# A change to a kernel

A Trainium2 kernel in raw Bass. Each change is traced through the code before it is run; then its result is given, and at the end why.

## The inputs

From the reference program:

~~~python
kernel_name = 'mk_macaron_d2_jaxref_r8_c3f962'
~~~

The reference program's inputs, by name, type and shape:

~~~text
L0_attn_x: float32 [16, 256, 128]
L0_attn_norm1_w: float32 [128]
L0_attn_Wx: float32 [128, 128]
L0_attn_Wy: float32 [128, 128]
L0_attn_conv_w: float32 [4, 128]
L0_attn_conv_b: float32 [128]
L0_attn_Wi: float32 [128, 128]
L0_attn_Wa: float32 [128, 128]
L0_attn_lam: float32 [128]
L0_attn_Wo: float32 [128, 128]
L0_attn_norm2_w: float32 [128]
L0_attn_Wg: float32 [128, 512]
L0_attn_Wu: float32 [128, 512]
L0_attn_Wd: float32 [512, 128]
L0_ffn_weight_q: int8 [128, 128]
L0_ffn_weight_scale: float32 [128]
L0_ffn_bias: float32 [128]
L1_attn_Wq: float32 [128, 128]
L1_attn_bq: float32 [128]
L1_attn_Wk: float32 [128, 128]
L1_attn_bk: float32 [128]
L1_attn_Wv: float32 [128, 128]
L1_attn_bv: float32 [128]
L1_attn_Wg: float32 [128, 128]
L1_attn_bg: float32 [128]
L1_attn_Wo: float32 [128, 128]
L1_attn_bo: float32 [128]
L1_ffn_Wg_s: float32 [256, 128]
L1_ffn_Wu_s: float32 [256, 128]
L1_ffn_Wd_s: float32 [128, 256]
L1_ffn_Wg: float32 [8, 256, 128]
L1_ffn_Wu: float32 [8, 256, 128]
L1_ffn_Wd: float32 [8, 128, 256]
L1_ffn_Wr: float32 [8, 128]
L1_ffn_rb: float32 [8]
~~~

## The kernel

This version passes the check below. Parts that the changes do not touch are left out, as marked.

~~~python
from contextlib import ExitStack
import concourse.bass as bass
from concourse import mybir
ALU = mybir.AluOpType
ACT = mybir.ActivationFunctionType
AX = mybir.AxisListType
F32 = mybir.dt.float32
BF16 = mybir.dt.bfloat16
I32 = mybir.dt.int32
U8 = mybir.dt.uint8
P = 128
B, S, D = 16, 256, 128
TOKENS = B * S
GROUP = 512
TILES = GROUP // P
GROUPS = TOKENS // GROUP
PAIRS = GROUPS // 2
SEQS = GROUP // S
HID = 512
HJ = HID // P
TAPS = 4
PAD = TAPS - 1
E_ROUTED, E_ALL, INNER = 8, 9, 256
IJ = INNER // P
SHARED = E_ROUTED
TOP_K = 2
NT = TOP_K * TOKENS // P + E_ROUTED
REGION = TOKENS + P
BLK = 8
OUT_RING = 4
NB = NT // BLK
ROW = D + 1
LEVELS = 7
LN_EPS, RMS_EPS, Q_EPS = 1e-5, 1e-6, 1e-6
MAGIC = 1.5 * 2.0 ** 23
C_CONST = 8.0
N1W, CW0, CB, LAM, N2W, BQ, BK, BG = 0, 1, 5, 6, 7, 8, 9, 10
NCOLS = 11
R_WS, R_QB, R_BV, R_BO, R_RB = 0, P, 2 * P, 3 * P, 4 * P
# ... lines 40 to 46 stand in the diff
    with ExitStack() as ctx:
        def sb(name, shape, dt=F32):
            return ctx.enter_context(nc.sbuf_tensor(name, shape, dt))
        def sem(name):
            return ctx.enter_context(nc.semaphore(name))
        ctx.enter_context(nc.allow_low_precision(reason="whole numbers below 2^24"))
        x = sb("x", [P, PAIRS, 2, GROUP])
        score = sb("score", [P, PAIRS, 2, TOP_K * TILES])
        carry = [sb(f"carry{h}", [P, E_ROUTED]) for h in range(2)]
        cnt = sb("cnt", [P, E_ROUTED])
        tl = sb("tl", [P, 4, E_ROUTED])
        tiles_e = sb("tiles_e", [P, E_ROUTED])
        cum = sb("cum", [P, E_ROUTED])
        padidx = sb("padidx", [P, E_ROUTED], I32)
        cmp = sb("cmp", [P, NT, E_ROUTED])
        cmpt = sb("cmpt", [P, NT, E_ROUTED])
        etabf = sb("etabf", [P, NT])
        stab = sb("stab", [P, NT])
        rtabf = sb("rtabf", [P, NT])
        etab = sb("etab", [P, NB, BLK], I32)
        rtab = sb("rtab", [P, NB, BLK], I32)
        zero_col = sb("zero_col", [P, 1])
        scratch2 = [sb(f"scratch2{h}", [P, 1]) for h in range(2)]
        ones8 = sb("ones8", [P, E_ROUTED])
        ones_bf = sb("ones_bf", [P, P], BF16)
        before_bf = sb("before_bf", [P, P], BF16)
        wq_int = sb("wq_int", [P, P, 2], I32)
        wq = sb("wq", [P, P], BF16)
        cols = sb("cols", [P, NCOLS])
        rows = sb("rows", [P, NROWS])
        w_sq = sb("w_sq", [P, 5, P])
        w_gu = sb("w_gu", [P, 2, HID])
        w_dn = sb("w_dn", [P, HJ, P])
        a_sq = sb("a_sq", [P, 5, P])
        e_gu = sb("e_gu", [P, E_ALL, 2, INNER])
        e_dn = sb("e_dn", [P, E_ALL, IJ, P])
        w_r = sb("w_r", [P, E_ROUTED])
        consts = sb("consts", [P, NCONST])
        ident = consts[:, K_ID:K_ID + P]
        ident_bf = sb("ident_bf", [P, P], BF16)
# ... lines 87 to 92 stand in the diff
        wgu_n = sb("wgu_n", [P, 2, HID])
        half_ws = sb("half_ws", [P, TILES, P])
        half_qb = sb("half_qb", [P, TILES, P])
        sp = sb("sp", [P, 4])
        decay = sb("decay", [P, 1])
        def two(name, shape, dt=F32):
            return [sb(f"{name}{h}", shape, dt) for h in range(2)]
        stats = two("stats", [P, 2, TILES, 6])
        msum = two("msum", [P, 2, TILES])
        mdif = two("mdif", [P, 2, TILES])
        m2 = two("m2", [P, 2, TILES])
        mean = two("mean", [P, 2, TILES])
        var = two("var", [P, 2, TILES])
        ve = two("ve", [P, 2, TILES])
        rstd = two("rstd", [P, 2, TILES])
        xn = two("xn", [P, TILES, ROW])
        xt = two("xt", [P, GROUP])
        amax = two("amax", [P, TILES])
        qs = two("qs", [P, TILES])
        qinv = two("qinv", [P, TILES])
        qt = two("qt", [P, TILES, P])
        qi = two("qi", [P, TILES, P], BF16)
        qit = two("qit", [P, GROUP], BF16)
        r2 = sb("r2", [P, 2, TILES])
# ... lines 117 to 120 left out
        bufA = two("bufA", [P, GROUP])
        bufB = two("bufB", [P, GROUP])
        bufC = two("bufC", [P, GROUP])
        bufD = two("bufD", [P, GROUP])
        bufE = two("bufE", [P, GROUP])
        h1 = two("h1", [P, TILES, P])
        ss = two("ss", [P, TILES])
        gate = two("gate", [P, HJ, GROUP])
        hid = two("hid", [P, HJ, GROUP])
        masks_wide = hid[0][:, :, :].rearrange("p j c -> p (j c)").bitcast(I32)
        at = two("at", [P, GROUP])
        across = two("across", [P, SEQS, P])
        tseg = two("tseg", [P, GROUP])
        tseg2 = two("tseg2", [P, GROUP // 2])
        probs = two("probs", [P, TILES, E_ROUTED])
        gt = [h1[h][:, 0:2, :].rearrange("p a (b e j) -> p (a b) e j", b=2, e=E_ROUTED) for h in range(2)]
        eq = [h1[h][:, 2:4, :].rearrange("p a (b e j) -> p (a b) e j", b=2, e=E_ROUTED) for h in range(2)]
        gxt = [xc[h][:, :, :].rearrange("p b s -> p (b s)") for h in range(2)]
        rank = two("rank", [P, TILES, E_ROUTED])
        chosen = two("chosen", [P, TILES, E_ROUTED], BF16)
        slot = two("slot", [P, TILES, E_ROUTED])
        slotf = two("slotf", [P, TOP_K, TILES, E_ROUTED])
        scoref = two("scoref", [P, TOP_K, TILES, E_ROUTED])
        sidx = two("sidx", [P, TOP_K * TILES], I32)
# ... lines 145 to 150 stand in the diff
        tdst = [sb(f"tdst{k}", [P, 1], I32) for k in range(BLK)]
        tout = [sb(f"tout{k}", [P, P]) for k in range(OUT_RING)]
        tint = two("tint", [P, P])
        tsil = two("tsil", [P, INNER])
        thid = two("thid", [P, INNER])
        thidt = two("thidt", [P, IJ, P])
        bank = [ctx.enter_context(nc.psum_tensor(f"bank{i}", [P, GROUP], F32)) for i in range(8)]
        def pb(h, k):
            return bank[4 * h + k]
        def gb(h, k):
            return bank[4 * h + k]
        def rb(h, k):
            return bank[4 * h + 2 + k]
        s_first = sem("s_first")
        s_load = sem("s_load")
        s_load2 = sem("s_load2")
        s_act_sp = sem("s_act_sp")
        s_const = sem("s_const")
        s_pool_const = sem("s_pool_const")
        s_act_const = sem("s_act_const")
        s_stats = [sem(f"s_stats{u}") for u in range(2)]
        s_mom = [sem(f"s_mom{u}") for u in range(2)]; s_mean = [sem(f"s_mean{u}") for u in range(2)]
        s_mv = [sem(f"s_mv{u}") for u in range(2)]
        s_ve = [sem(f"s_ve{u}") for u in range(2)]
        s_rstd = [sem(f"s_rstd{u}") for u in range(2)]
        s_xn = [sem(f"s_xn{u}") for u in range(2)]
        s_xq = sem("s_xq"); s_xl = sem("s_xl"); s_x = sem("s_x")
        s_xtr = [sem(f"s_xtr{u}") for u in range(2)]
        s_xt = [sem(f"s_xt{u}") for u in range(2)]
        s_root = [sem(f"s_root{u}") for u in range(2)]
        s_amax = sem("s_amax"); s_qs = sem("s_qs"); s_qinv = sem("s_qinv"); s_qmul = sem("s_qmul")
        s_qclip = sem("s_qclip"); s_qi = sem("s_qi"); s_qtr = sem("s_qtr"); s_qit = sem("s_qit")
        s_qy = sem("s_qy"); s_qz = sem("s_qz"); s_qxb = sem("s_qxb")
        s_xb = sem("s_xb"); s_xp = sem("s_xp"); s_ms = sem("s_ms"); s_r2 = sem("s_r2")
        s_t = sem("s_t"); s_ttr = sem("s_ttr"); s_tx = sem("s_tx")
        s_conv = sem("s_conv"); s_y = sem("s_y"); s_gates = sem("s_gates"); s_sig = sem("s_sig")
        s_a = sem("s_a"); s_a2 = sem("s_a2"); s_om = sem("s_om"); s_sq = sem("s_sq"); s_ix = sem("s_ix")
        s_b = sem("s_b"); s_scan = sem("s_scan"); s_yb = sem("s_yb"); s_hy = sem("s_hy")
        s_mix = sem("s_mix"); s_h1 = sem("s_h1"); s_ss = sem("s_ss"); s_s2a = sem("s_s2a"); s_s2 = sem("s_s2")
        s_u = sem("s_u"); s_utr = sem("s_utr"); s_ut = sem("s_ut"); s_fg = sem("s_fg"); s_fu = sem("s_fu")
        s_gelu = sem("s_gelu"); s_hid = sem("s_hid"); s_ffn = sem("s_ffn"); s_xh = sem("s_xh")
        s_qkp = sem("s_qkp"); s_qkc = sem("s_qkc"); s_gp = sem("s_gp"); s_v = sem("s_v"); s_qk = sem("s_qk"); s_vb = sem("s_vb")
        s_q0 = sem("s_q0"); s_lvl = sem("s_lvl"); s_upd = sem("s_upd")
        s_pred = sem("s_pred"); s_cross = sem("s_cross"); s_cc = sem("s_cc"); s_o = sem("s_o")
        s_oc = sem("s_oc"); s_op = sem("s_op"); s_xbo = sem("s_xbo"); s_dg = sem("s_dg")
# ... lines 196 to 202 stand in the diff
        s_sg = sem("s_sg"); s_su = sem("s_su"); s_silu = sem("s_silu"); s_sh = sem("s_sh"); s_sd = sem("s_sd")
        s_xsh = sem("s_xsh")
        s_add0 = sem("s_add0"); s_add1 = sem("s_add1")
        s_got = [sem(f"s_got{h}") for h in range(2)]
        s_in = [sem(f"s_in{k}") for k in range(BLK)]
        s_st = [sem(f"s_st{k}") for k in range(OUT_RING)]
        s_tt = sem("s_tt"); s_ttc = sem("s_ttc"); s_tgu = sem("s_tgu"); s_tsil = sem("s_tsil")
        s_thid = sem("s_thid"); s_tht = sem("s_tht"); s_thc = sem("s_thc"); s_tdn = sem("s_tdn")
        s_tyc = sem("s_tyc"); s_tdst = sem("s_tdst")
        s_out = sem("s_out")
        FIRST, LOADS = 5, 8
        SCAT = 16 * TOP_K * TILES
        XL_AHEAD = 2
        def xg(i, h):
            return x[:, i, h, :].rearrange("p (t d) -> p t d", t=TILES)
        def seqs(buf):
            return buf[:, :].rearrange("p (b s) -> p b s", b=SEQS)
        def n(i, h, ph=0):
            return 2 * i + (h + 1 + GROUPS * ph)
        def body(i, ph=0):
            return i + (1 + PAIRS * ph)
        def tile_mm(pe, ps, lhs, rhs, w=P):
            for t in range(TILES):
                m = pe.matmul(ps[:, t * w:(t + 1) * w], lhs[:, t * P:(t + 1) * P], rhs, start=True, stop=True)
# ... lines 227 to 231 left out
        def ln_stats(dve, i, u, ph):
# ... lines 233 to 245 left out
            dve.scalar_tensor_tensor(out=var[u][:, :, :], in0=m2[u][:, :, :], scalar=1.0 / D, in1=mdif[u][:, :, :],
# ... lines 247 to 260 left out
        def ln_apply(dve, i, u, ph, dst):
            for h in range(2):
                dve.wait_ge(s_rstd[u], n(i, h, ph))
                for t in range(TILES):
                    m = dve.tensor_scalar(dst[h][:, t, 0:D], xg(i, h)[:, t, :], mean[u][:, h, t:t + 1],
                                          rstd[u][:, h, t:t + 1], ALU.subtract, ALU.mult)
                m.then_inc(s_xn[u], 1)
        def xt_tensor(pe, i, u, ph, src, k, banks):
            for h in range(2):
                pe.wait_ge(s_xn[u], n(i, h, ph))
                transposes(pe, banks(h), src[h], ident).then_inc(s_xtr[u], 1)
        def xt_scalar(act, i, u, k, dst, banks):
            for h in range(2):
                act.wait_ge(s_xtr[u], n(i, h, k))
                act.activation(dst[h], banks(h)[:, :], ACT.Copy).then_inc(s_xt[u], 1)
        block = ctx.enter_context(nc.Block())
        def quant_ln_vector(dve, i, p):
            if p:
                dve.wait_ge(s_xl, (2 if isinstance(i, int) and i == 0 else GROUPS) + XL_AHEAD)
            ln_stats(dve, i, 0, p)
        def quant_apply_vector(dve, i, p):
            ln_apply(dve, i, 0, p, qxn)
        def quant_max_vector(dve, i, p):
            for h in range(2):
                dve.wait_ge(s_xn[0], n(i, h, p))
# ... lines 286 to 319 left out
        def quant_gpsimd(pool, i, p):
            for h in range(2):
                pool.wait_ge(s_xn[0], n(i, h, p))
# ... lines 323 to 330 left out
        def quant_scalar(act, i, p):
            for h in range(2):
                act.wait_ge(s_qtr, n(i, h, p))
                act.activation(qit[h][:, :], pb(h, 0)[:, 0:GROUP // 2].bitcast(BF16), ACT.Copy).then_inc(s_qit, 1)
# ... lines 335 to 338 left out
        def front_norm_vector(dve, i):
# ... lines 340 to 345 left out
            ln_apply(dve, i, 1, 0, xn)
# ... lines 347 to 375 left out
        def front_mixed_vector(dve, i):
            for h in range(2):
                dve.wait_ge(s_mix, n(i, h))
                dve.tensor_tensor(h1[h][:, :, :], xn[h][:, :, 0:D],
                                  pb(h, 1)[:, :].rearrange("p (t d) -> p t d", t=TILES), ALU.add).then_inc(s_h1, 1)
        def ffn_hidden_vector(dve, i, j):
            for h in range(2):
                dve.wait_ge(s_gelu, i * (2 * HJ) + (2 * j + h + 1))
                dve.wait_ge(s_fu, i * (2 * HJ) + (2 * j + h + 1))
                dve.tensor_tensor(hid[h][:, j, :], gate[h][:, j, :], pb(h, 3)[:, :], ALU.mult).then_inc(s_hid, 1)
# ... lines 386 to 437 left out
        def ffn_up_tensor(pe, i, j):
            for h in range(2):
                if j:
                    pe.wait_ge(s_gelu, i * (2 * HJ) + (2 * (j - 1) + h + 1))
                    pe.wait_ge(s_hid, i * (2 * HJ) + (2 * (j - 1) + h + 1))
# ... lines 443 to 447 left out
        def ffn_down_tensor(pe, i):
            for h in range(2):
                pe.wait_ge(s_hid, i * (2 * HJ) + (2 * (HJ - 1) + h + 1))
                for t in range(TILES):
                    for j in range(HJ):
                        m = pe.matmul(pb(h, 2)[:, t * P:(t + 1) * P], hid[h][:, j, t * P:(t + 1) * P],
                                      w_dn[:, j, :], start=(j == 0), stop=(j == HJ - 1))
                m.then_inc(s_ffn, 1)
        def front_in_scalar(act, i):
            for h in range(2):
                act.wait_ge(s_r2, n(i, h))
                act.wait_ge(s_xn[1], n(i, h))
                for t in range(TILES):
                    m = act.activation(tt[h][:, t, :], xn[h][:, t, 0:D], ACT.Copy, scale=r2[:, h, t:t + 1])
                m.then_inc(s_t, 1)
            for h in range(2):
                act.wait_ge(s_ttr, n(i, h))
                act.activation(xt[h][:, :], pb(h, 0)[:, :], ACT.Copy).then_inc(s_tx, 1)
            for h in range(2):
                act.wait_ge(s_xb, n(i, h))
                act.activation(xp[h][:, :, PAD:], seqs(pb(h, 1)), ACT.Copy)
# ... lines 469 to 484 left out
        def front_norm2_scalar(act, i):
            for h in range(2):
                act.wait_ge(s_h1, n(i, h))
                for t in range(TILES):
                    m = act.activation(bufD[h][:, t * P:(t + 1) * P], h1[h][:, t, :], ACT.Square, scale=float(D) ** -0.5,
                                       accum_out=ss[h][:, t:t + 1])
                m.then_inc(s_ss, 1)
            for h in range(2):
                act.wait_ge(s_s2, n(i, h))
                for t in range(TILES):
                    m = act.activation(tt[h][:, t, :], h1[h][:, t, :], ACT.Copy, scale=r2[:, h, t:t + 1])
                m.then_inc(s_u, 1)
            for h in range(2):
                act.wait_ge(s_utr, n(i, h))
                act.activation(ut[h], pb(h, 0)[:, :], ACT.Copy).then_inc(s_ut, 1)
        def ffn_scalar(act, i, j):
            for h in range(2):
                act.wait_ge(s_fg, i * (2 * HJ) + (2 * j + h + 1))
                act.activation(gate[h][:, j, :], pb(h, 2)[:, :], ACT.Gelu_apprx_tanh).then_inc(s_gelu, 1)
        def when(i, step, *rest):
            if i is not None:
                step(*rest[:1], i, *rest[1:])
# ... lines 507 to 557 left out
            quant_apply_vector(dve, q, 1)
            ffn_hidden_vector(dve, m, 1)
            quant_max_vector(dve, q, 1)
            quant_round_vector(dve, q, 1)
            ffn_hidden_vector(dve, m, 2)
            quant_clip_vector(dve, q, 1)
            ffn_hidden_vector(dve, m, 3)
            quant_add_vector(dve, q, 1)
            ffn_add_vector(dve, m)
        def ffn_quant_gpsimd(pool, m, q):
            ln_gpsimd(pool, q, 0, 1)
            quant_gpsimd(pool, q, 1)
        def ffn_quant_tensor(pe, m, q):
            for j in range(HJ):
                ffn_up_tensor(pe, m, j)
            quant_tensor(pe, q, 1)
            ffn_down_tensor(pe, m)
        def ffn_quant_scalar(act, m, q):
            for j in range(HJ):
                ffn_scalar(act, m, j)
            quant_scalar(act, q, 1)
        def in_three_steps(eng, body_of):
            body_of(eng, 1, 0, None)
            with eng.Fori(0, PAIRS - 2) as i:
# ... lines 582 to 595 stand in the diff
                dve.tensor_tensor(probs[h][:, :, :], rb(h, 1)[:, 0:TILES * E_ROUTED].rearrange("p (t e) -> p t e", t=TILES),
                                  rows[:, None, R_RB:R_RB + E_ROUTED].to_broadcast([P, TILES, E_ROUTED]),
                                  ALU.add).then_inc(s_rlb, 1)
        def route_rank_vector(dve, i, p):
            for h in range(2):
                dve.wait_ge(s_pr, n(i, h, p))
                pj = probs[h][:, :, None, :].to_broadcast([P, TILES, E_ROUTED, E_ROUTED])
                pe_ = probs[h][:, :, :, None].to_broadcast([P, TILES, E_ROUTED, E_ROUTED])
                dve.tensor_tensor(gt[h][:, :, :, :], pj, pe_, ALU.is_gt)
                dve.tensor_tensor(eq[h][:, :, :, :], pj, pe_, ALU.is_equal).then_inc(s_cmp, 1)
            for h in range(2):
                dve.wait_ge(s_cmp, n(i, h, p))
                dve.tensor_tensor(eq[h][:, :, :, :], eq[h][:, :, :, :],
                                  lower[:, None, :, :].to_broadcast([P, TILES, E_ROUTED, E_ROUTED]),
                                  ALU.mult).then_inc(s_cml, 1)
            for h in range(2):
                dve.wait_ge(s_cml, n(i, h, p))
                dve.tensor_tensor(gt[h][:, :, :, :], gt[h][:, :, :, :], eq[h][:, :, :, :], ALU.add).then_inc(s_cms, 1)
            for h in range(2):
                dve.wait_ge(s_cms, n(i, h, p))
                dve.tensor_reduce(rank[h][:, :, :], gt[h][:, :, :, :], AX.X, ALU.add).then_inc(s_rank, 1)
            for h in range(2):
                dve.wait_ge(s_rank, n(i, h, p))
                for r in range(TOP_K):
                    dve.tensor_scalar(first2[h][:, r, :, :], rank[h][:, :, :], float(r), None, ALU.is_equal)
                dve.tensor_scalar(chosen[h][:, :, :], rank[h][:, :, :], float(TOP_K), None, ALU.is_lt).then_inc(s_first2, 1)
        def route_rows_vector(dve, i, p):
            for h in range(2):
                dve.wait_ge(s_pref, n(i, h, p))
                dve.wait_ge(s_slot, 2 * i + (h + 1 + (GROUPS + 1) * p))
                pref = rb(h, 1)[:, 0:(TILES + 1) * E_ROUTED].rearrange("p (t e) -> p t e", e=E_ROUTED)
                dve.tensor_tensor(slot[h][:, :, :], pref[:, 0:TILES, :],
                                  carry[h][:, None, :].to_broadcast([P, TILES, E_ROUTED]), ALU.add)
                dve.tensor_tensor(carry[1 - h][:, :], carry[h][:, :], pref[:, TILES, :], ALU.add).then_inc(s_slot, 1)
            for h in range(2):
                dve.wait_ge(s_slot, 2 * i + (h + 2 + (GROUPS + 1) * p))
                bc = [P, TOP_K, TILES, E_ROUTED]
                dve.tensor_tensor(slotf[h][:, :, :, :], first2[h][:, :, :, :], slot[h][:, None, :, :].to_broadcast(bc), ALU.mult)
                for r in range(TOP_K):
                    m = dve.scalar_tensor_tensor(out=scoref[h][:, r, :, :], in0=first2[h][:, r, :, :], scalar=0.5,
                                                 in1=probs[h][:, :, :], op0=ALU.mult, op1=ALU.mult)
                m.then_inc(s_prod, 1)
            for h in range(2):
                dve.wait_ge(s_prod, n(i, h, p))
                dve.tensor_reduce(sidx[h][:, :], slotf[h][:, :, :, :].rearrange("p r t e -> p (r t) e"), AX.X, ALU.add)
                dve.tensor_reduce(score[:, i, h, :], scoref[h][:, :, :, :].rearrange("p r t e -> p (r t) e"),
                                  AX.X, ALU.add).then_inc(s_idx, 1)
        def shared_hidden_vector(dve, i, p, j):
            for h in range(2):
                dve.wait_ge(s_silu, 2 * IJ * i + (2 * j + h + 1 + GROUPS * IJ * p))
                dve.wait_ge(s_su, 2 * IJ * i + (2 * j + h + 1 + GROUPS * IJ * p))
                dve.tensor_tensor(hid[h][:, j, :], gate[h][:, j, :], rb(h, 1 - j)[:, :], ALU.mult).then_inc(s_sh, 1)
        def shared_add_vector(dve, i, p):
            for h in range(2):
                dve.wait_ge(s_sd, n(i, h, p))
                dve.scalar_tensor_tensor(out=x[:, i, h, :], in0=rb(h, 1)[:, :], scalar=0.5, in1=x[:, i, h, :],
                                         op0=ALU.mult, op1=ALU.add).then_inc(s_xsh, 1)
        def route_gpsimd(pool, i, p):
            for h in range(2):
                pool.wait_ge(s_idx, n(i, h, p))
                pool.wait_ge(s_xn2, n(i, h, p))
                pool.sem_inc(s_carry, 1)
                for r in range(TOP_K):
                    for t in range(TILES):
                        k = r * TILES + t
# ... lines 661 to 667 stand in the diff
        def shared_gate_tensor(pe, i, p, j, halves_of=(0, 1)):
            for h in halves_of:
                if j:
                    pe.wait_ge(s_silu, 2 * IJ * i + (2 * (j - 1) + h + 1 + GROUPS * IJ * p))
                pe.matmul(rb(h, 0)[:, :], e_gu[:, SHARED, 0, j * P:(j + 1) * P], xt[h][:, :],
                          start=True, stop=True).then_inc(s_sg, 1)
        def shared_up_tensor(pe, i, p, j, halves_of=(0, 1)):
            for h in halves_of:
                if j:
                    pe.wait_ge(s_silu, 2 * IJ * i + (2 * (IJ - 1) + h + 1 + GROUPS * IJ * p))
                else:
                    pe.wait_ge(s_slot, 2 * i + (h + 2 + (GROUPS + 1) * p))
                pe.matmul(rb(h, 1 - j)[:, :], e_gu[:, SHARED, 1, j * P:(j + 1) * P], xt[h][:, :],
                          start=True, stop=True).then_inc(s_su, 1)
        def route_counts_tensor(pe, i, p):
            for h in range(2):
                pe.wait_ge(s_first2, n(i, h, p))
                for t in range(TILES + 1):
                    dst = rb(h, 1)[:, t * E_ROUTED:(t + 1) * E_ROUTED]
                    for u in range(t):
                        m = pe.matmul(dst, ones_bf[:, :], chosen[h][:, u, :], start=(u == 0), stop=(u == t - 1 and t == TILES))
                    if t < TILES:
                        pe.matmul(dst, before_bf[:, :], chosen[h][:, t, :], start=(t == 0), stop=True)
                m.then_inc(s_pref, 1)
        def shared_down_tensor(pe, i, p, halves_of=(0, 1), tiles=range(TILES)):
            for h in halves_of:
                if tiles[0] == 0:
                    pe.wait_ge(s_sh, 2 * IJ * i + (2 * (IJ - 1) + h + 1 + GROUPS * IJ * p))
                for t in tiles:
                    for j in range(IJ):
                        m = pe.matmul(rb(h, 1)[:, t * P:(t + 1) * P], hid[h][:, j, t * P:(t + 1) * P],
                                      e_dn[:, SHARED, j, :], start=(j == 0), stop=(j == IJ - 1))
                if tiles[-1] == TILES - 1:
                    m.then_inc(s_sd, 1)
        def route_scalar(act, i, p):
            xt_scalar(act, i, 1, p, [xt[h][:, :] for h in range(2)], lambda h: rb(h, 0))
# ... lines 704 to 712 stand in the diff
                    act.wait_ge(s_sg, 2 * IJ * i + (2 * j + h + 1 + GROUPS * IJ * p))
                    act.activation(gate[h][:, j, :], rb(h, 0)[:, :], ACT.Silu).then_inc(s_silu, 1)
        TAB = 9
        def tables_vector(dve, p):
            k = [TAB * p]
            def done(ins):
                k[0] += 1
                ins.then_inc(s_tab, 1)
                dve.wait_ge(s_tab, k[0])
            def over_e(a, w):
                return a[:, None, :].to_broadcast([P, w, E_ROUTED])
            dve.wait_ge(s_slot, (GROUPS + 1) * (p + 1))
            done(dve.tensor_tensor(cnt[:, :], carry[0][:, :], region, ALU.subtract))
            dve.tensor_tensor(padidx[:, :], cnt[:, :], consts[:, K_PAD:K_PAD + E_ROUTED], ALU.add)
            done(dve.tensor_scalar(tl[:, 0, :], cnt[:, :], 1.0 / P, (P / 2 - 0.5) / P, ALU.mult, ALU.add))
            done(dve.tensor_scalar(tl[:, 1, :], tl[:, 0, :], MAGIC, None, ALU.add))
            done(dve.tensor_scalar(tiles_e[:, :], tl[:, 1, :], -MAGIC, None, ALU.add))
            done(dve.tensor_tensor_scan(cum[:, :], ones8[:, :], tiles_e[:, :], 0.0, ALU.mult, ALU.add))
            done(dve.tensor_tensor(cmp[:, :, :], consts[:, K_J:K_J + NT, None].to_broadcast([P, NT, E_ROUTED]),
                                   over_e(cum, NT), ALU.is_ge))
            dve.tensor_tensor(cmpt[:, :, :], cmp[:, :, :], over_e(tiles_e, NT), ALU.mult)
            dve.tensor_reduce(etab[:, :, :].rearrange("p a b -> p (a b)"), cmp[:, :, :], AX.X, ALU.add)
            done(dve.tensor_reduce(etabf[:, :], cmp[:, :, :], AX.X, ALU.add))
            dve.tensor_reduce(stab[:, :], cmpt[:, :, :], AX.X, ALU.add)
            done(dve.scalar_tensor_tensor(out=rtabf[:, :], in0=etabf[:, :], scalar=float(REGION),
                                          in1=consts[:, K_J128:K_J128 + NT], op0=ALU.mult, op1=ALU.add))
            done(dve.scalar_tensor_tensor(out=rtab[:, :, :].rearrange("p a b -> p (a b)"), in0=stab[:, :], scalar=-float(P),
                                          in1=rtabf[:, :], op0=ALU.mult, op1=ALU.add))
        away = consts[:, K_AWAY:]
        def padding_rows(pool, n):
            if n == 1:
                pool.wait_ge(s_zfill, 16 * E_ROUTED)
            for e in range(E_ROUTED):
                pool.memset(tin[e][:, 0:D], 0.0)
            for e in range(E_ROUTED):
                k = (E_ROUTED if n == 0 else 0) + e
                m = pool.tensor_tensor(tin[e][:, D:ROW], away[:, k:k + 1], zero_col[:, :], ALU.add)
# ... lines 750 to 758 left out
        def lag(i, k, d):
            b, kk = (i, k - d) if k >= d else (i - 1, k - d + BLK)
            if isinstance(i, int) and not 0 <= b < NB:
                return None
            return b, kk
        def step_value(eng, i, k, c):
            v = i * BLK + (k + c)
            return v if isinstance(v, int) else eng.snap(v)
# ... lines 767 to 776 left out
        def experts_sync(sp_, p):
            pad_sync(sp_, p)
            sp_.wait_ge(s_scat[0], SCAT * PAIRS * (p + 1))
            sp_.wait_ge(s_scat[1], SCAT * PAIRS * (p + 1))
            sp_.wait_ge(s_pad, 16 * E_ROUTED * (p + 1))
            sp_.wait_ge(s_tab, TAB * (p + 1))
            def block_of(i):
                for k in range(BLK):
                    if isinstance(i, int) and i >= NB:
                        continue
                    row = sp_.value_load(rtab[0:1, i, k:k + 1], min_val=0, max_val=E_ROUTED * REGION + (E_ROUTED - 1) * P)
                    if not (isinstance(i, int) and i == 0 and p == 0):
# ... lines 789 to 791 left out
        def experts_tensor(pe, p):
            pe.wait_ge(s_tab, TAB * (p + 1))
            pe.wait_ge(s_xsh, GROUPS * (p + 1))
            def block_of(i):
                loaded = i * 16 + 16 * (1 + NB * p)
                loaded = loaded if isinstance(i, int) else pe.snap(loaded)
# ... lines 798 to 802 left out
                for k in range(BLK):
                    v = step_value(pe, i, k, NT * p)
                    def transpose_in(b, kk):
                        pe.wait_ge(s_in[kk], loaded)
                        pe.transpose(bank[2 + kk % 2][:, 0:P], tin[kk][:, 0:D], ident).then_inc(s_tt, 1)
# ... lines 808 to 817 left out
                    def down(b, kk):
                        e = expert(b, kk)
                        pe.wait_ge(s_thc, v)
                        if isinstance(i, int) and i == NB:
# ... lines 822 to 828 left out
        def experts_scalar(act, p):
            def block_of(i):
                for k in range(BLK):
# ... lines 832 to 835 left out
                    def copy_hidden(b, kk):
                        act.wait_ge(s_tht, v)
                        act.activation(thidt[kk % 2][:, :, :], bank[4 + kk % 2][:, 0:INNER].rearrange("p (j c) -> p j c", j=IJ),
                                       ACT.Copy).then_inc(s_thc, 1)
                    stages(i, k, (1, silu), (2, copy_hidden))
            over_blocks(act, block_of)
        def experts_gpsimd(pool, p):
            def block_of(i):
                for k in range(BLK):
                    v = step_value(pool, i, k, NT * p + 1)
                    def store(b, kk):
                        pool.wait_ge(s_tyc, v)
                        pool.sem_inc(s_carry, 1)
# ... lines 849 to 853 left out
        def experts_vector(dve, p):
            def block_of(i):
                for k in range(BLK):
                    v = step_value(dve, i, k, NT * p + 1)
                    def copy_in(b, kk):
                        dve.wait_ge(s_tt, v)
                        dve.tensor_copy(tdst[kk][:, :], tin[kk][:, D:ROW]).then_inc(s_tdst, 1)
# ... lines 861 to 865 left out
                    def copy_out(b, kk):
                        dve.wait_ge(s_tdn, v)
                        turns = BLK // OUT_RING
                        if not (isinstance(b, int) and b == 0 and p == 0 and kk < OUT_RING):
# ... lines 870 to 876 left out
        def fetch_sync(sp_, i, p, after=None):
            for h in range(2):
                if after is not None:
                    sp_.wait_ge(s_add1, n(after, h, p))
                for r in range(TOP_K):
                    src = rows_done[r * TOKENS:(r + 1) * TOKENS, :].rearrange("(a h t p) d -> p a h t d", h=2, t=TILES, p=P)
                    sp_.dma_start(got[h][:, r * TILES:(r + 1) * TILES, :], src[:, i, h, :, :]).then_inc(s_got[h], 16)
        def combine_vector(dve, i, p):
            for h in range(2):
                for r in range(TOP_K):
                    if r == 0:
                        dve.wait_ge(s_got[h], 16 * TOP_K * (i + (1 + PAIRS * p)))
# ... lines 889 to 945 left out
        def gla_gpsimd(pool, i):
            for h in range(2):
                pool.wait_ge(s_xn[0], n(i, h, 2))
                pool.tensor_tensor(xg(i, h), xg(i, h), rows[:, None, R_BO:R_BO + P].to_broadcast([P, TILES, P]),
                                   ALU.add).then_inc(s_xbo, 1)
        def gla_in_tensor(pe, i):
            xt_tensor(pe, i, 0, 2, tt, 0, lambda h: gb(h, 0))
            for h in range(2):
                pe.wait_ge(s_xt[0], n(i, h))
                if not (isinstance(i, int) and i == 0):
# ... lines 956 to 1017 left out
        def gla_out_scalar(act, i):
            for h in range(2):
                act.wait_ge(s_cross, n(i, h))
                act.activation(across[h][:, :, :], gb(h, 1)[:, 0:SEQS * P].rearrange("p (b c) -> p b c", b=SEQS),
                               ACT.Copy).then_inc(s_cc, 1)
            for h in range(2):
                act.wait_ge(s_o, n(i, h))
                act.activation(bufE[h][:, :], gb(h, 0)[:, :], ACT.Copy).then_inc(s_oc, 1)
# ... lines 1026 to 1035 left out
            when(q, quant_max_vector, dve, 1)
            when(q, quant_round_vector, dve, 1)
            when(q, quant_clip_vector, dve, 1)
            when(r, route_bias_vector, dve, 0)
            when(r, route_rank_vector, dve, 0)
            when(r, route_rows_vector, dve, 0)
            when(q, quant_add_vector, dve, 1)
            for j in range(IJ):
                when(r, shared_hidden_vector, dve, 0, j)
            when(r, shared_add_vector, dve, 0)
        def quant_route_gpsimd(pool, q, r):
            when(q, quant_gpsimd, pool, 1)
            when(r, route_gpsimd, pool, 0)
        def quant_route_tensor(pe, q, r):
            when(r, route_logits_tensor, pe, 0)
            when(r, shared_gate_tensor, pe, 0, 0)
            when(q, quant_tensor, pe, 1)
            when(r, route_counts_tensor, pe, 0)
            when(r, shared_gate_tensor, pe, 0, 1)
            for j in range(IJ):
                when(r, shared_up_tensor, pe, 0, j)
            when(r, shared_down_tensor, pe, 0)
        def quant_route_scalar(act, q, r):
            when(q, ln_root_scalar, act, 0, 1)
# ... lines 1060 to 1065 stand in the diff
            gla_ln_vector(dve, i)
            ln_apply(dve, i, 0, 2, tt)
        def gla_ln_vector(dve, i):
            dve.wait_ge(s_add1, n(i, 1))
            dve.memset(scratch2[1][:, :], 0.0)
            ln_stats(dve, i, 0, 2)
        def gla_apply_vector(dve, i):
            ln_root_vector(dve, i, 0, PAIRS - 1)
            ln_apply(dve, i, 0, 2, tt)
        def routed_ln_vector(dve, i):
            gla_add_vector(dve, i)
            dve.wait_ge(s_x, n(i, 1))
            dve.memset(scratch2[0][:, :], 0.0)
            ln_stats(dve, i, 1, 2)
        def gla_route_vector(dve, g, r, c):
            when(c, combine_vector, dve, 0)
            when(r, routed_ln_vector, dve)
            when(c, gla_ln_vector, dve)
            when(r, route_apply_vector, dve, 1)
            when(g, gla_gates_vector, dve)
            when(r, route_bias_vector, dve, 1)
            when(g, gla_level_vector, dve, 0)
            when(r, route_rank_vector, dve, 1)
            when(g, gla_level_vector, dve, 1)
# ... lines 1090 to 1105 left out
            when(g, gla_in_tensor, pe)
            when(g, gla_in2_tensor, pe)
            when(g, gla_diagonal_tensor, pe)
            when(r, route_logits_tensor, pe, 1)
            first, last = range(TILES // 2), range(TILES // 2, TILES)
            for lv in range(LEVELS):
                for h in range(2):
                    when(g, gla_level_tensor, pe, lv, (h,))
                    if lv == 0:
                        when(r, shared_gate_tensor, pe, 1, 0, (h,))
                    elif lv == 2:
                        when(r, shared_gate_tensor, pe, 1, 1, (h,))
                    elif lv in (3, 4):
                        when(r, shared_up_tensor, pe, 1, lv - 3, (h,))
                    elif (lv, h) == (5, 1):
                        when(r, shared_down_tensor, pe, 1, (0,), first)
                    elif (lv, h) == (6, 0):
                        when(r, shared_down_tensor, pe, 1, (0,), last)
                    elif (lv, h) == (6, 1):
                        when(r, shared_down_tensor, pe, 1, (1,))
                if lv == 1:
                    when(r, route_counts_tensor, pe, 1)
        def gla_route_scalar(act, g, r, c):
            when(r, gla_out_scalar, act)
# ... lines 1130 to 1135 stand in the diff
            body_of(eng, 0, None, 1)
            with eng.Fori(0, PAIRS - 2) as i:
                body_of(eng, i + 1, i, i + 2)
            body_of(eng, PAIRS - 1, PAIRS - 2, None)
            body_of(eng, None, PAIRS - 1, None)
        def in_two_steps(eng, both, alone=0):
            for i in range(alone):
                both(eng, i + 1, i)
            with eng.Fori(alone, PAIRS - 1) as i:
                both(eng, i + 1, i)
            both(eng, None, PAIRS - 1)
        @block.sync
        def _(sp_):
            sp_.dma_start(x[:, 0, :, :], x_in[:, 0, :, :]).then_inc(s_first, 16)
            for dst, src in ((cols, cols_in), (rows, rows_in), (consts, consts_in)):
                sp_.dma_start(dst[:, :], src).then_inc(s_first, 16)
            sp_.dma_start(wq_int[:, :, :], wq64.bitcast(I32).rearrange("p (n w) -> p n w", w=2)).then_inc(s_first, 16)
            for g in range(1, PAIRS):
                sp_.dma_start(x[:, g, :, :], x_in[:, g, :, :]).then_inc(s_load, 16)
            sp_.dma_start(w_sq[:, :, :], l0_sq).then_inc(s_load, 16)
            sp_.dma_start(w_gu[:, :, :], l0_gu).then_inc(s_load, 16)
            sp_.dma_start(masks_wide, masks_in).then_inc(s_load, 16)
            sp_.dma_start(w_dn[:, :, :], l0_dn).then_inc(s_load, 16)
            sp_.dma_start(w_r[:, :], moe_r).then_inc(s_load, 16)
# ... lines 1160 to 1167 left out
            for p in range(2):
# ... lines 1169 to 1171 left out
                with sp_.Fori(0, PAIRS - 1) as i:
# ... lines 1173 to 1176 left out
            sp_.dma_start(out[:, PAIRS - 1, :, :], x[:, PAIRS - 1, :, :]).then_inc(s_out, 16)
            sp_.wait_ge(s_out, 16 * PAIRS)
        @block.vector
        def _(dve):
# ... lines 1181 to 1192 left out
            dve.tensor_copy(before_bf[:, :], consts[:, K_BEFORE:K_BEFORE + P]).then_inc(s_const, 1)
# ... lines 1194 to 1204 left out
            ffn_quant_vector(dve, PAIRS - 1, 0)
# ... lines 1206 to 1215 left out
            with dve.Fori(0, PAIRS) as i:
                combine_vector(dve, i, 1)
        @block.gpsimd
        def _(pool):
# ... lines 1220 to 1229 left out
            ffn_quant_gpsimd(pool, PAIRS - 1, 0)
# ... lines 1231 to 1238 left out
        def _(pe):
# ... lines 1240 to 1245 left out
            ffn_quant_tensor(pe, PAIRS - 1, 0)
# ... lines 1247 to 1252 left out
        def _(act):
# ... lines 1254 to 1264 left out
            ffn_quant_scalar(act, PAIRS - 1, 0)
# ... lines 1266 to 1268 left out
            experts_scalar(act, 1)
def kernel(**inputs):
    import numpy as np
    import concourse.bacc as bacc
    from concourse.bass_utils import run_bass_kernel_spmd as run
    v = {k: np.asarray(a) for k, a in inputs.items()}
    c = np.ascontiguousarray
    def across(*vectors):
        return c(np.broadcast_to(np.concatenate(vectors)[None, :], (P, sum(len(a) for a in vectors))))
    def tokens(a):
        return a.reshape(PAIRS, 2, TILES, P, D).transpose(3, 0, 1, 2, 4).reshape(P, PAIRS, 2, GROUP)
    gate_up = np.stack([np.concatenate([v["L1_ffn_Wg"], v["L1_ffn_Wg_s"][None]]),
                        np.concatenate([v["L1_ffn_Wu"], v["L1_ffn_Wu_s"][None]])], axis=1)
    down = np.concatenate([v["L1_ffn_Wd"], v["L1_ffn_Wd_s"][None]])
    row = np.arange(P)[:, None]
    levels = []
    for lv in range(LEVELS - 1):
        w = 1 << lv
        col = np.arange(64)[None, :] // w
        levels.append(np.tile((row // w == 2 * col), (1, TILES)))
    levels.append(np.tile(row == np.arange(P)[None, :], (1, TILES)))
    masks = np.concatenate(levels, axis=1).astype(np.int32)
    ee = np.arange(E_ROUTED)
    region = np.tile(ee * REGION, (P, 1))
    consts = np.concatenate([np.eye(P), row < np.arange(P)[None, :],
# ... lines 1294 to 1300 stand in the diff
        "wq64": v["L0_ffn_weight_q"].T.astype(np.int64),
        "cols_in": np.stack([v["L0_attn_norm1_w"], *v["L0_attn_conv_w"], v["L0_attn_conv_b"], v["L0_attn_lam"],
                             v["L0_attn_norm2_w"], v["L1_attn_bq"], v["L1_attn_bk"], v["L1_attn_bg"]], axis=1),
        "rows_in": across(v["L0_ffn_weight_scale"], v["L0_ffn_bias"], v["L1_attn_bv"], v["L1_attn_bo"], v["L1_ffn_rb"]),
        "l0_sq": np.stack([v["L0_attn_" + k] for k in ("Wx", "Wy", "Wi", "Wa", "Wo")], axis=1),
        "l0_gu": np.stack([v["L0_attn_Wg"], v["L0_attn_Wu"]], axis=1),
        "l0_dn": v["L0_attn_Wd"].reshape(HJ, P, D).transpose(1, 0, 2),
        "l1_sq": np.stack([v["L1_attn_" + k] for k in ("Wq", "Wk", "Wv", "Wg", "Wo")], axis=1),
        "moe_gu": gate_up.transpose(3, 0, 1, 2),
        "moe_dn": down.transpose(2, 0, 1).reshape(IJ, P, E_ALL, D).transpose(1, 2, 0, 3),
        "moe_r": v["L1_ffn_Wr"].T,
        "consts_in": consts,
        "masks_in": masks,
    }
    nc = bacc.Bacc("TRN2", target_bir_lowering=False, num_devices=1)
    args, feed = [], {}
    for name, a in arrays.items():
        feed[name] = c(a)
        args.append(nc.dram_tensor(name, a.shape, mybir.dt.from_np(a.dtype), kind="ExternalInput").ap())
    args.append(nc.dram_tensor("rows_by_expert", ((E_ROUTED + 1) * REGION, ROW), F32, kind="Internal").ap())
    args.append(nc.dram_tensor("rows_done", (TOP_K * TOKENS + 2 * E_ROUTED * P, D), F32, kind="Internal").ap())
    args.append(nc.dram_tensor("out", (P, PAIRS, 2, GROUP), F32, kind="ExternalOutput").ap())
    macaron_kernel(nc, *args)
    r = run(nc, [feed], core_ids=[0])
    got = r.results[0]["out"]
    return c(got.reshape(P, PAIRS, 2, TILES, D).transpose(1, 2, 3, 0, 4).reshape(B, S, D))
~~~

## The check

Each version is built for the chip and then run in the instruction-level simulator with its race detector on. The run must end, and the outputs must be finite and agree with the reference within bounds. A version can fail by a data race, a semaphore race, a deadlock, NaN or inf, wrong values, a read of memory that it has not written, or a refusal by the build. The simulator fills memory that was never written with NaN and refuses most reads of bytes that still belong to an earlier tile. The race detector takes semaphore waits and drains, with what follows from them, as order. Queue order serves between TensorE's matmuls and transposes, except in the row-tile case below; on another engine it does not order a compute instruction's write after an earlier compute instruction's read, whatever the distance. It also counts as data races, when nothing orders them, two engines on one PSUM bank and 32-partition quadrant, reads included; two matmuls from different row tiles of one tiling mode into one bank and quadrant; and two Pool instructions in which different Q7 cores both read or both write the same 16 partitions, the cores being counted from each operand's start partition. A wait on an engine's compute instruction covers its earlier compute instructions. Most reads of SBUF or PSUM bytes last written under another tensor's name are refused, padding included.

## Change 1, to the kernel above

~~~diff
--- before.py
+++ after.py
@@ -40,7 +40,7 @@
 NROWS = 4 * P + E_ROUTED
 K_ID, K_BEFORE, K_LOWER, K_REGION, K_PAD, K_J, K_J128 = 0, P, 2 * P, 2 * P + 64, 2 * P + 72, 2 * P + 80, 2 * P + 80 + NT
 K_TOKEN = K_J128 + NT
-K_AWAY = K_TOKEN + TOKENS // P
+K_AWAY = K_TOKEN + TOP_K * TOKENS // P
 NCONST = K_AWAY + 2 * E_ROUTED
 def macaron_kernel(nc, x_in, wq64, cols_in, rows_in, l0_sq, l0_gu, l0_dn, l1_sq, moe_gu, moe_dn, moe_r,
                    consts_in, masks_in, rows_by_expert, rows_done, out):
@@ -87,6 +87,7 @@
         masks = sb("masks", [P, (LEVELS - 1) * 256 + GROUP], U8)
         lower = consts[:, K_LOWER:K_LOWER + 64].rearrange("p (e j) -> p e j", e=E_ROUTED)
         region = consts[:, K_REGION:K_REGION + E_ROUTED]
+        result_rows = consts[:, K_TOKEN:K_AWAY].rearrange("p (r a h t) -> p r a h t", r=TOP_K, a=PAIRS, h=2)
         neg_half = sb("neg_half", [P, TILES])
         rms_eps = sb("rms_eps", [P, TILES])
         wx_n = sb("wx_n", [P, 2, P])
@@ -145,6 +146,7 @@
         first2 = two("first2", [P, TOP_K, TILES, E_ROUTED])
         xn2 = two("xn2", [P, TILES, ROW])
         got = two("got", [P, TOP_K * TILES, P])
+        rn = [hid[h][:, HJ - 1, :].rearrange("p (t d) -> p t d", t=TILES) for h in range(2)]
         qxn = [got[h][:, 0:TILES, :] for h in range(2)]
         ut = [got[h][:, TILES:, :].rearrange("p t d -> p (t d)") for h in range(2)]
         tin = [sb(f"tin{k}", [P, ROW]) for k in range(BLK)]
@@ -196,7 +198,7 @@
         s_rl = sem("s_rl"); s_rlb = sem("s_rlb"); s_pr = sem("s_pr"); s_cmp = sem("s_cmp")
         s_cml = sem("s_cml"); s_cms = sem("s_cms"); s_rank = sem("s_rank"); s_first2 = sem("s_first2")
         s_pref = sem("s_pref"); s_slot = sem("s_slot"); s_prod = sem("s_prod"); s_idx = sem("s_idx")
-        s_ids = sem("s_ids"); s_xn2 = sem("s_xn2"); s_carry = sem("s_carry")
+        s_xn2 = sem("s_xn2"); s_carry = sem("s_carry")
         s_scat = [sem(f"s_scat{h}") for h in range(2)]
         s_tab = sem("s_tab")
         s_zero = sem("s_zero"); s_padding = sem("s_padding"); s_zfill = sem("s_zfill"); s_pad = sem("s_pad")
@@ -582,14 +584,7 @@
                 body_of(eng, i + 2, i + 1, i)
             body_of(eng, None, PAIRS - 1, PAIRS - 2)
         def route_apply_vector(dve, i, p):
-            if not (isinstance(i, int) and i == 0 and p == 0):
-                for h in range(2):
-                    dve.wait_ge(s_scat[h], SCAT * i + SCAT * PAIRS * p)
-            ln_apply(dve, i, 1, 1 + p, xn)
-            for h in range(2):
-                ids = consts[:, K_TOKEN:K_AWAY].rearrange("p (a h t) -> p a h t", h=2, t=TILES)[:, i, h, :]
-                dve.tensor_scalar(xn[h][:, :, D], ids, 0.0, None, ALU.add)
-                dve.tensor_scalar(xn2[h][:, :, D], ids, float(TOKENS), None, ALU.add).then_inc(s_ids, 1)
+            ln_apply(dve, i, 1, 1 + p, rn)
         def route_bias_vector(dve, i, p):
             for h in range(2):
                 dve.wait_ge(s_rl, n(i, h, p))
@@ -661,7 +656,7 @@
                         pool.indirect_dma_start(out=rows_by_expert, out_offset=bass.IndirectOffsetOnAxis(
                             ap=sidx[h][:, k:k + 1], axis=0), in_=(xn, xn2)[r][h][:, t, :], in_offset=None).then_inc(s_scat[h], 16)
         def route_logits_tensor(pe, i, p):
-            xt_tensor(pe, i, 1, 1 + p, xn, p, lambda h: rb(h, 0))
+            xt_tensor(pe, i, 1, 1 + p, rn, p, lambda h: rb(h, 0))
             for h in range(2):
                 pe.wait_ge(s_xt[1], n(i, h, p))
                 tile_mm(pe, rb(h, 1), xt[h], w_r[:, :], E_ROUTED).then_inc(s_rl, 1)
@@ -704,9 +699,15 @@
             for h in range(2):
                 act.wait_ge(s_rlb, n(i, h, p))
                 act.activation(probs[h][:, :, :], probs[h][:, :, :], ACT.Sigmoid).then_inc(s_pr, 1)
-            for h in range(2):
-                act.wait_ge(s_ids, n(i, h, p))
-                act.activation(xn2[h][:, :, 0:D], xn[h][:, :, 0:D], ACT.Copy).then_inc(s_xn2, 1)
+        def route_rows_scalar(act, i, p):
+            for h in range(2):
+                act.wait_ge(s_xn[1], n(i, h, 1 + p))
+                if not (isinstance(i, int) and i == 0 and p == 0):
+                    act.wait_ge(s_scat[h], SCAT * i + SCAT * PAIRS * p)
+                for r, rows_of in enumerate((xn, xn2)):
+                    act.activation(rows_of[h][:, :, 0:D], rn[h], ACT.Copy)
+                    m = act.activation(rows_of[h][:, :, D], result_rows[:, r, i, h, :], ACT.Copy)
+                m.then_inc(s_xn2, 1)
         def shared_scalar(act, i, p):
             for j in range(IJ):
                 for h in range(2):
@@ -1060,6 +1061,7 @@
             when(r, ln_root_scalar, act, 1, 1)
             when(r, route_scalar, act, 0)
             when(q, quant_scalar, act, 1)
+            when(r, route_rows_scalar, act, 0)
             when(r, shared_scalar, act, 0)
         def gla_start_vector(dve, i):
             combine_vector(dve, i, 0)
@@ -1130,6 +1132,7 @@
             when(g, gla_in_scalar, act)
             when(g, gla_in2_scalar, act)
             when(r, route_scalar, act, 1)
+            when(r, route_rows_scalar, act, 1)
             when(r, shared_scalar, act, 1)
             when(c, ln_root_scalar, act, 0, 2)
         def over_gla_route(eng, body_of):
@@ -1294,7 +1297,7 @@
                              np.tile((ee[None, :] < ee[:, None]).reshape(1, -1), (P, 1)),
                              region, region + row, np.tile(np.arange(NT), (P, 1)),
                              np.tile(np.arange(NT) * P, (P, 1)),
-                             np.arange(TOKENS).reshape(TOKENS // P, P).T,
+                             np.arange(TOP_K * TOKENS).reshape(TOP_K * TOKENS // P, P).T,
                              TOP_K * TOKENS + np.arange(2 * E_ROUTED) * P + row], axis=1).astype(np.float32)
     arrays = {
         "x_in": tokens(v["L0_attn_x"].reshape(TOKENS, D)),
~~~

### Trace

1. Hunks in order.
- `K_AWAY` moves up by 32 columns; `NCONST` follows.
- New view `result_rows` over `consts[:, K_TOKEN:K_AWAY]`.
- New `rn`, an alias of `hid[h][:, 3, :]`.
- Semaphore `s_ids` is removed.
- `route_apply_vector` loses its `s_scat` waits and the id writes; LayerNorm now lands in `rn`.
- `route_logits_tensor` transposes `rn`.
- `route_scalar` loses the `xn2` copy. New `route_rows_scalar` (ScalarE) waits on `s_xn[1]` and `s_scat`, fills `xn` and `xn2`, and increments `s_xn2`.
- It is called before `shared_scalar` in both route phases.
- The host table becomes `np.arange(TOP_K * TOKENS)`.

2. Constants. B·S = 4096, so GROUPS = 8, PAIRS = 4, NT = 72. `K_TOKEN:K_AWAY` is 2·4096/128 = 64 columns, and (r a h t) = 2·4·2·4 = 64. Host column c on partition q holds 128c + q; r = 1 begins at c = 32, which is 4096 + token. The old code wrote `ids` and `ids + TOKENS`, the same values. The last 16 columns still follow at `K_AWAY`, so `away` is right. The growth is 128 bytes per partition; the full total cannot be formed from the printed lines.

3. Operand legality. The ScalarE copies go SBUF to SBUF in fp32: `rn[h]` is [P,4,128] into `rows_of[h][:, :, 0:D]`, and [P,4] into column D with a step of 129 elements. Row numbers up to 8191 are exact in fp32. The Trainium skill's SBUF page wants partitions from dim 0 only, and these operands keep that. Index `i` is a loop value on ScalarE as it was on VectorE. The row numbers come from `consts`, which is loaded before use, and both parts of each 129-wide row are written before `s_xn2`.

4. Does `rn` collide with `hid` users? In the shared expert, `hid[h][:, j, :]` has j in 0..1, so index 3 is clear there. The last earlier reader is `ffn_down_tensor(pe, PAIRS - 1)`, which increments `s_ffn`; `ffn_add_vector`, later on the VectorE queue, has its body left out, so its wait cannot be quoted. The GLA bodies are partly left out too; no printed line of theirs names `hid`.

5. Is `rn` overwritten at pair i+1 while still being read? Readers at pair i are the TensorE transposes and `route_rows_scalar`. The transposes reach VectorE through `s_xtr`, `s_xt`, `s_rl` and `route_bias_vector`'s wait. ScalarE runs `route_rows_scalar` for both halves and then `shared_scalar`; `dve.wait_ge(s_silu, ...)` in `shared_hidden_vector` therefore covers the copies. VectorE's pair i+1 comes later in the queue. Closed for phase 0.

6. `xn` and `xn2` reuse. At i = 0, p = 0 there is no scatter to wait for, and the front phase's VectorE reads of `xn` precede the `ln_apply` that raises `s_xn[1]`. At i = 1, ScalarE waits for `s_scat[h]` >= 128, since SCAT = 16·2·4 = 128. At i = 3 it waits for 384. At i = 0, p = 1 it waits for 512. Each is exactly all earlier scatters of that half. The increment on the last copy covers the three before it, and Pool waits `s_xn2` at `n(i, h, p)`, one per half. The counts agree.

7. Can the new ScalarE wait deadlock? At pair i it needs Pool's scatters of pair i−1, which need `s_idx` and `s_xn2` of pair i−1. Both come from earlier queue positions that do not depend on pair i's ScalarE work. No cycle shows.

8. What else did the removed VectorE wait on `s_scat` protect? The scatters read `ap=sidx[h][:, k:k + 1]` as well as the rows. `sidx` is one tensor per half, reused by every pair, and VectorE writes it in `route_rows_vector`: `dve.tensor_reduce(sidx[h][:, :], ...)`. Formerly VectorE at pair i waited `s_scat[h]` >= 128·i before this, so pair i−1's eight scatters per half had finished with their indices. The question is whether another chain still gives that order.

9. Phase 0, the write at pair 1 against the scatters of pair 0. Before the write VectorE waits, by printed lines:
- `s_rl`, from the logits matmuls, behind `s_xt` and `s_xn`;
- `s_pr`, from `route_scalar`'s sigmoid;
- `s_cmp` to `s_rank`, its own;
- `s_pref`, from `route_counts_tensor`, which waits `s_first2`;
- `s_slot` and `s_prod`, its own.

ScalarE does wait `s_scat` >= 128 at pair 1, but in `route_rows_scalar`, after `route_scalar`. The sigmoid's `s_pr` therefore precedes that wait and carries nothing of it.

10. Could TensorE carry it? The first ScalarE increment of any use after the `s_scat` wait is `s_silu` of pair 1. TensorE first waits for it in `shared_gate_tensor(..., j=1)`, and in `quant_route_tensor` that call stands after `route_counts_tensor`. So `s_pref` of pair 1 does not carry it. VectorE's own `s_silu` wait, in `shared_hidden_vector`, stands after `route_rows_vector`. What VectorE carries in from pair 0 is `s_silu` of pair 0, behind which ScalarE waited on no scatter at all.

11. Could Pool carry it? `quant_route_gpsimd` runs `quant_gpsimd(q)` and then `route_gpsimd(r)`, so Pool work seen through pair r's quant step precedes pair r's scatters. A wait on pair 2's quant work could cover the issue of pair 0's scatters, and the quant bodies are partly left out. Such a wait would still not be a scatter completion; the skill's DMA page says the ordering an author has is the full completion semaphore, here `s_scat`.

The last trip is barer: `both(eng, None, PAIRS - 1)` has no quant step. VectorE at pair 3 writes `sidx` with nothing of Pool's after pair 2's scatters to wait on, while those scatters may still be queued or reading their indices.

12. Phase 1 for comparison. TensorE does `shared_gate_tensor(pe, 1, 1, (h,))` at level 2, after `s_silu`, so a later level result could carry the scatter wait to VectorE. Where `route_rows_vector` sits in `gla_route_vector` is left out. Phase 0 comes first in any case.

13. Other removed order: `score` is indexed by pair, and `slotf`, `scoref` and `first2` are read by VectorE only. Only `sidx` is both reused and read by the scatters.

14. Weighing. The id table, the `rn` reuse and the row copies hold up as printed. The fault is in the wait that moved to ScalarE: it still guards `xn` and `xn2` but no longer stands before VectorE's rewrite of `sidx`. Pair 1 against pair 0 in phase 0 is the first such pair, and the last trip lacks even an indirect order. The race detector should report a write to `sidx` unordered with the indirect DMA's index read. The remaining doubt is a wait in a left-out VectorE line at the start of the step. The forecast is a data race.

Verdict before the run: it fails with a data race (chance of passing: 12 in 100).

### Result

The version failed with a data race.

~~~text
RaceCondition: Single-core race (core 0)
WRITE(sidx0) without proper synchronization with prior op READ(sidx0) that updates s_scat0 to 16, but this WRITE only waited on s_scat0 >= 0.
Prior Instruction I-4355 :  PL DMACopy out=[dt.float32@rows_by_expert_set:[[129, 38016], [1, 129]]] in=[dt.float32@xn0_set:[[516, 128], [1, 129]], dt.int32@sidx0_set:[[8, 128], [1, 1]], R[Pool_last_index_4353]] queue=qPoolDynamic mode=Copy oob_is_err=True cce_op=AluOpType.bypass single_packet=False ant_dge_precooked=False  update:S[s_scat0]+=16
Current Instruction I-2302 : DVE TensorReduce wait:S[s_prod]>=R[DVE_tmp_2249] out=[dt.int32@sidx0_set:[[8, 128], [1, 8]]] in=[dt.float32@slotf0_set:[[64, 128], [8, 8], [1, 8]]] op=AluOpType.add axis=AxisListType.X 
~~~

## Trying a fix

Steps 8 to 11 found this: `I-2302`, the `TensorReduce` into `sidx0`, is unordered with the index read of scatter `I-4355`, which takes `s_scat0` to 16. VectorE must again wait for earlier pairs' scatters, directly before rewriting `sidx[h]`; `rn` itself needs no such wait.

~~~diff
--- before.py
+++ after.py
@@ -633,4 +633,6 @@
             for h in range(2):
                 dve.wait_ge(s_prod, n(i, h, p))
+                if not (isinstance(i, int) and i == 0 and p == 0):
+                    dve.wait_ge(s_scat[h], SCAT * i + SCAT * PAIRS * p)
                 dve.tensor_reduce(sidx[h][:, :], slotf[h][:, :, :, :].rearrange("p r t e -> p (r t) e"), AX.X, ALU.add)
                 dve.tensor_reduce(score[:, i, h, :], scoref[h][:, :, :, :].rearrange("p r t e -> p (r t) e"),
~~~

The wait asks for 128 per earlier pair and 512 more in phase 1, so every earlier index read of that half is complete. Pair i's scatters follow `s_idx`, raised after the wait, so the count cannot run ahead; pair i-1's scatters need nothing of pair i, so no deadlock shows. A left-out user of `hid` index 3, or the unprinted space total, could still hide a second fault. A pass is likely. Chance of passing: 86 in 100.

The patched version passed the check.

The run confirms that the race on `sidx` is gone and no second fault shows in the simulator; the patched version was not run on a chip. The patch cures the fault and keeps the `rn` change. "need nothing of pair i" is false: in `quant_route_gpsimd`, pair i-1's scatters stand behind `quant_gpsimd` of pair i, though not behind its route work.

## Why change 1 failed

Before the change, VectorE waited on `s_scat[h]` in `route_apply_vector`, ahead of that pair's writes to the scattered rows and to `sidx[h]`, so one wait guarded the rows and their indices. The change moved the wait to ScalarE's `route_rows_scalar`, which VectorE's rewrite of `sidx[h]` in phase 0 does not follow.

On a chip (not run) the engines are independent by the Trainium skill's overview, and unsynchronised access is a real hazard: a late index read could send rows to wrong places. The rule, a full completion semaphore before reuse, comes from the skill's DMA page.

The trace in hindsight. The forecast was right. Step 8 decided it by asking what else the removed wait protected; steps 9 and 10 then showed that `s_pr` and `s_pref` do not carry it. Step 13 is false as worded: "Only `sidx` is both reused and read by the scatters". The scatters also read `xn` and `xn2`, reused every pair, though guarded on ScalarE as step 6 found. Step 7's "do not depend on pair i's ScalarE work" is too wide for phase 0: pair i-1's scatters stand behind pair i's quant step, which has ScalarE work of its own (`ln_root_scalar`). That work stands earlier in ScalarE's queue than pair i's new wait, so its finding of no cycle holds. Step 11's last-trip argument and step 4 lean on left-out lines. The result settles step 14's doubt about a wait in a left-out VectorE line. The patched version's pass agrees with steps 2, 3, 6 and 7 in the simulator.

To carry over. When a wait on a DMA's completion semaphore moves to another engine, list every buffer that DMA reads or writes, its index operand included. Check that each later rewrite of bytes that it reads, and each later access to bytes that it writes, is still ordered after the DMA's completion, by that wait or otherwise.
